# Convolution of the third block shared between the vector, scalar and Pool engines, with a reordered start-up

A Trainium2 kernel in raw Bass, reviewed for correctness before it was run.

## The reference

~~~python
import numpy as np
import jax
import jax.numpy as jnp
def _softmax(x, axis=-1):
    return jax.nn.softmax(x, axis=axis)
def _gelu(x):
    return jax.nn.gelu(x, approximate=True)
def _silu(x):
    return jax.nn.silu(x)
def _sigmoid(x):
    return jax.nn.sigmoid(x)
def _layernorm(x, axis=-1, eps=1e-05):
    m = jnp.mean(x, axis=axis, keepdims=True)
    v = jnp.var(x, axis=axis, keepdims=True)
    return (x - m) / jnp.sqrt(v + eps)
def _scatter_add(tgt, idx, src, axis=0):
    return tgt.at[idx].add(src)
def _segment_sum(src, seg, n):
    return jax.ops.segment_sum(src, seg, n)
kernel_name = 'mk_cond_resid_d2_seqx_r4_ea204d'
def setup_inputs(seed: int=0):
    np.random.seed(seed)
    _w = jnp.asarray
    def _rec_inputs():
        import jax
        import jax.numpy as jnp
        _rk = jax.random.key(seed)
        x = -0.000125 + 0.9999 * jax.random.normal(jax.random.fold_in(_rk, 1), (16, 256, 512), jnp.float32)
        _lenS = 256 - jax.random.randint(jax.random.fold_in(_rk, 7), (16,), 0, max(1, 256 // 4) + 1, jnp.int32)
        _lenS2 = 256 - jax.random.randint(jax.random.fold_in(_rk, 8), (16,), 0, max(1, 256 // 4) + 1, jnp.int32)
        cond_2048 = 0.000782532 + 0.100527 * jax.random.normal(jax.random.fold_in(_rk, 11), (16, 512), jnp.float32)
        return (x, cond_2048)
    x, cond_2048 = _rec_inputs()
    def _L0_cond_setup():
        import jax, jax.numpy as jnp
        import numpy as np
        key = jax.random.key(seed)
        k1, k2 = jax.random.split(key)
        B, T, C, K = (4, 1024, 512, 4)
        x = jax.random.normal(k1, (B, T, C), dtype=jnp.float32)
        w = jax.random.normal(k2, (K, 1, C), dtype=jnp.float32) * 0.1
        return {'x': x, 'w': w}
    _L0_cond_all = _L0_cond_setup()
    _L0_cond_in = {k: v for k, v in _L0_cond_all.items() if k in ()}
    del _L0_cond_all
    def _L1_cond_setup():
        import jax, jax.numpy as jnp
        import numpy as np
        B, T, D = (16, 128, 512)
        key = jax.random.key(seed)
        k0, k1, k2, k3 = jax.random.split(key, 4)
        scale = 1.0 / np.sqrt(D)
        return {'initial_state': jax.random.normal(k0, (B, D), jnp.float32), 'inputs': jax.random.normal(k1, (B, T, D), jnp.float32), 'W_ih': jax.random.normal(k2, (D, 3 * D), jnp.float32) * scale, 'W_hh': jax.random.normal(k3, (D, 3 * D), jnp.float32) * scale, 'b_ih': jnp.zeros((3 * D,), jnp.float32), 'b_hh': jnp.zeros((3 * D,), jnp.float32)}
    _L1_cond_all = _L1_cond_setup()
    _L1_cond_in = {k: v for k, v in _L1_cond_all.items() if k in ('W_ih', 'W_hh', 'b_ih', 'b_hh')}
    del _L1_cond_all
    return {'x': x, 'cond_2048': cond_2048, 'L1_cond_W_ih': _L1_cond_in['W_ih'], 'L1_cond_W_hh': _L1_cond_in['W_hh'], 'L1_cond_b_ih': _L1_cond_in['b_ih'], 'L1_cond_b_hh': _L1_cond_in['b_hh']}
def reference(x, cond_2048, L1_cond_W_ih, L1_cond_W_hh, L1_cond_b_ih, L1_cond_b_hh):
    import jax
    import jax.numpy as jnp
    def _L0_cond_ref(x, w):
        import jax, jax.numpy as jnp
        import numpy as np
        K = w.shape[0]
        C = x.shape[-1]
        y = jax.lax.conv_general_dilated(x, w, window_strides=(1,), padding=[(K - 1, 0)], dimension_numbers=('NHC', 'HIO', 'NHC'), feature_group_count=C)
        return y
    def _L1_cond_ref(initial_state, inputs, W_ih, W_hh, b_ih, b_hh):
        import jax, jax.numpy as jnp
        import numpy as np
        B, T, D = (16, 128, 512)
        def cell(h, x):
            gi = x @ W_ih + b_ih
            gh = h @ W_hh + b_hh
            i_r, i_z, i_n = jnp.split(gi, 3, axis=-1)
            h_r, h_z, h_n = jnp.split(gh, 3, axis=-1)
            r = jax.nn.sigmoid(i_r + h_r)
            z = jax.nn.sigmoid(i_z + h_z)
            n = jnp.tanh(i_n + r * h_n)
            h_new = (1.0 - z) * n + z * h
            return (h_new, h_new)
        xs = jnp.swapaxes(inputs, 0, 1)
        _, hs = jax.lax.scan(cell, initial_state, xs)
        return jnp.swapaxes(hs, 0, 1)
    x = x + _L0_cond_ref(x, cond_2048[:, None, :])
    x = x + _L1_cond_ref(cond_2048, x, L1_cond_W_ih, L1_cond_W_hh, L1_cond_b_ih, L1_cond_b_hh)
    return x
_drawn_inputs = setup_inputs
def setup_inputs(seed=0):
    import zlib
    import numpy as np
    out = dict(_drawn_inputs(seed))
    spreads = {'L1_cond_b_ih': (0.0, 0.1), 'L1_cond_b_hh': (0.0, 0.1)}
    factors = {}
    for name, (base, spread) in spreads.items():
        noise = np.random.default_rng([zlib.crc32(name.encode()), seed]).standard_normal(out[name].shape)
        drawn = base * np.exp(spread * noise) if base else spread * noise
        out[name] = jnp.asarray(drawn.astype(out[name].dtype))
    for name, factor in factors.items():
        out[name] = (out[name] * factor).astype(out[name].dtype)
    return out
~~~

## The kernel before

This version passed the check below.

~~~python
import concourse.bass as bass
from concourse import mybir
from contextlib import ExitStack
F32 = mybir.dt.float32
F32R = mybir.dt.float32r
ALU = mybir.AluOpType
ACT = mybir.ActivationFunctionType
P = 128
J, C, D = 4, 4, 32
B, T, F = 16, 256, 512
K = 16
R, Z, N = 0, 1, 2
CB = C * B
H = 2
CH = C // H
HB = CH * B
BLOCKS = [8, 8] + [16] * 15
STARTS = [sum(BLOCKS[:k]) for k in range(len(BLOCKS))]
NB = len(BLOCKS)
TB = max(BLOCKS)
LAP = 128
WARM = 60
WHOLE = 2
FIRST = 2
PROD = 4
AHEAD = 5
RING = 4
def build(nc, x, cond, w_ih, w_hh, b_ih, b_hh, out):
    assert sum(BLOCKS) == T and J * D == P
    ctx = ExitStack()
    with ctx:
        def sb(name, shape, dt=F32):
            return ctx.enter_context(nc.sbuf_tensor(name, shape, dt))
        def pb(name):
            return ctx.enter_context(nc.psum_tensor(name, [P, 512], F32))
        def sem(name):
            return ctx.enter_context(nc.semaphore(name))
        xs = sb("xs", [P, C, (K - 1 + LAP) * B])
        x1 = sb("x1", [P, RING, C, TB * B])
        xhi, xlo = (sb(n, [P, 2, C, TB * B], F32R) for n in ("xhi", "xlo"))
        whi, wlo = (sb(n, [P, C, 3 * C * P], F32R) for n in ("whi", "wlo"))
        wih = sb("wih", [P, C, 3 * C * P])
        whh = sb("whh", [P, C, 3 * F])
        prod = sb("prod", [P, PROD, max(BLOCKS[:FIRST]) * B])
        cnd = sb("cnd", [P, C, B])
        bih = sb("bih", [P, 3 * C])
        bhh = sb("bhh", [P, 3 * C])
        bsum = sb("bsum", [P, 3 * C])
        bhn = sb("bhn", [P, C, B])
        gates = sb("gates", [P, 2, TB, 4 * CB])
        rz = sb("rz", [P, H, 2, HB, 2])
        an = sb("an", [P, H, HB, 2])
        zcp = sb("zcp", [P, H, HB, 2])
        nzh = sb("nzh", [P, H, HB, 2])
        hp = sb("hp", [P, 2, CB, 2])
        gt = sb("gt", [P, H, 3 * CH, D])
        zeros = sb("zeros", [P, 512], mybir.dt.bfloat16)
        arg = sb("arg", [P, H, 2 * HB])
        pg = [pb(f"pg{f}") for f in range(H)]
        pgi = [pb(f"pgi{i}") for i in range(2)]
        pwarm = pb("pwarm")
        s_wih = [sem(f"s_wih{c}") for c in range(C)]
        s_whh, s_small, s_xl = sem("s_whh"), sem("s_small"), [sem(f"s_xl{k}") for k in range(NB)]
        s_out = [sem(f"s_out{k}") for k in range(NB)]
        s_init = sem("s_init")
        s_bias = sem("s_bias")
        s_cv = sem("s_cv")
        s_pr = sem("s_pr")
        s_pa = sem("s_pa")
        s_xhi = sem("s_xhi")
        s_xlo = sem("s_xlo")
        s_whi = sem("s_whi")
        s_wlo = sem("s_wlo")
        s_gi = sem("s_gi")
        s_ev = sem("s_ev")
        def halves(name):
            return [sem(f"{name}{f}") for f in range(H)]
        s_gh = halves("s_gh")
        s_trz = halves("s_trz")
        s_tn = halves("s_tn")
        s_u = halves("s_u")
        s_hn = halves("s_hn")
        s_rz = halves("s_rz")
        s_zc = halves("s_zc")
        s_zh = halves("s_zh")
        s_an = halves("s_an")
        s_n = halves("s_n")
        s_h = halves("s_h")
        s_o = sem("s_o")
        block = ctx.enter_context(nc.Block())
        def h_of(t, f=None):
            return hp[:, (t + 1) % 2, slice(None) if f is None else slice(f * HB, (f + 1) * HB), 1]
        def gi(k, i, f):
            return gates[:, k % 2, i, f * 2 * HB:(f + 1) * 2 * HB]
        def gin(k, i, a, n):
            at = 2 * CB + 2 * a
            if isinstance(i, slice):
                return gates[:, k % 2, i, at:at + 2 * n].rearrange("p t (n s) -> p t n s", s=2)
            return gates[:, k % 2, i, at:at + 2 * n].rearrange("p (n s) -> p n s", s=2)
        def pairs(a):
            return a.rearrange("p n s -> p (n s)")
        step_of = [(k, t - STARTS[k]) for k in range(NB) for t in range(STARTS[k], STARTS[k] + BLOCKS[k])]
        def conv_ops(k):
            if k < FIRST:
                return [(tap, c) for tap in range(K) for c in range(C - 1)]
            return [(tap, c) for two in (0, 2) for tap in range(K) for c in (two, two + 1)]
        CONVOLVED = [sum(len(conv_ops(m)) for m in range(k + 1)) for k in range(NB)]
        NU = 3 * C
        def share(total, window, t):
            a, b = window
            return range(total * min(max(t - a, 0), b - a) // (b - a), total * min(max(t + 1 - a, 0), b - a) // (b - a))
        CONV = {2: (0, 7), 3: (7, 15)} | {k: (STARTS[k] - 2 * TB, STARTS[k] - TB - 2) for k in range(4, NB)}
        SPLIT = {2: (5, 5, 7, 7), 3: (11, 12, 15, 15)}
        SPLIT |= {k: tuple(STARTS[k] - TB + d for d in (-8, -7, -2, -1)) for k in range(4, NB)}
        PRODUCT = {1: (0, STARTS[1]), 2: (8, STARTS[2])} | {k: (STARTS[k] - TB, STARTS[k]) for k in range(3, NB)}
        def parts(k):
            return 1 if k < WHOLE else 3
        def units_done(k, t):
            per = C * parts(k)
            return [q // per for q in share(NU * per, PRODUCT[k], t) if q % per == per - 1]
        @block.sync
        def _(sp):
            def store(k):
                a, n = STARTS[k], BLOCKS[k]
                sp.wait_ge(s_o, a + n)
                sp.dma_start(out[:, :, a * B:(a + n) * B], x1[:, k % RING, :, 0:n * B]).then_inc(s_out[k], 16)
            sp.dma_start(cnd[:, :, :], cond).then_inc(s_small, 16)
            sp.dma_start(bih[:, :], b_ih).then_inc(s_small, 16)
            sp.dma_start(bhh[:, :], b_hh).then_inc(s_small, 16)
            for k in range(NB):
                a, n = STARTS[k], BLOCKS[k]
                if k == 2:
                    sp.wait_ge(s_whh, 16)
                if a >= LAP:
                    sp.wait_ge(s_cv, CONVOLVED[STARTS.index(a - LAP + n)])
                before = K - 1 if a == LAP else 0
                at = K - 1 + a % LAP
                sp.dma_start(xs[:, :, (at - before) * B:(at + n) * B],
                             x[:, :, (a - before) * B:(a + n) * B]).then_inc(s_xl[k], 16)
                if k >= AHEAD:
                    store(k - AHEAD)
            for k in range(NB - AHEAD, NB):
                store(k)
            for k in range(NB):
                sp.wait_ge(s_out[k], 16)
        @block.gpsimd
        def _(pool):
            pool.memset(zeros[:, :], 0.0).then_inc(s_init, 1)
            pool.memset(xs[:, :, 0:(K - 1) * B], 0.0).then_inc(s_init, 1)
            pool.memset(rz[:, :, :, :, :], 0.0).then_inc(s_init, 1)
            pool.memset(zcp[:, :, :, :], 0.0).then_inc(s_init, 1)
            def xlo_of(k, c):
                pool.wait_ge(s_xhi, C * (k - WHOLE) + c + 1)
                n = BLOCKS[k] * B
                pool.tensor_tensor(xlo[:, k % 2, c, 0:n], x1[:, k % RING, c, 0:n],
                                   xhi[:, k % 2, c, 0:n].bitcast(F32), ALU.subtract).then_inc(s_xlo, 1)
            def wlo_of(q):
                c, at = q // 2, slice(q % 2 * 3 * F // 2, (q % 2 + 1) * 3 * F // 2)
                pool.wait_ge(s_whi, c + 1)
                pool.tensor_tensor(wlo[:, c, at], wih[:, c, at], whi[:, c, at].bitcast(F32),
                                   ALU.subtract).then_inc(s_wlo, 1)
            def add_taps(k):
                a, n = STARTS[k], BLOCKS[k]
                o = x1[:, k % RING, C - 1, 0:n * B]
                for tap in range(K):
                    v = K * k + tap
                    pool.wait_ge(s_pr, v + 1)
                    if tap:
                        pool.wait_ge(s_pa, v)
                    pool.tensor_tensor(o, o if tap else xs[:, C - 1, (K - 1 + a) * B:(K - 1 + a + n) * B],
                                       prod[:, v % PROD, 0:n * B], ALU.add).then_inc(s_pa, 1)
            pool.wait_ge(s_xl[0], 16)
            add_taps(0)
            wlo_of(0)
            wlo_of(1)
            pool.wait_ge(s_xl[1], 16)
            add_taps(1)
            def add_out(t):
                k, i = step_of[t]
                for f in range(H):
                    pool.wait_ge(s_h[f], t + 2)
                o = x1[:, k % RING, :, i * B:(i + 1) * B]
                pool.tensor_tensor(o, o, h_of(t).rearrange("p (c b) -> p c b", c=C), ALU.add).then_inc(s_o, 1)
            for t in range(T):
                for f in range(H):
                    pool.wait_ge(s_rz[f], t + 1)
                    pool.wait_ge(s_h[f], t + 1)
                    pool.tensor_tensor(nzh[:, f, :, 1], rz[:, f, 1, :, 1], h_of(t - 1, f),
                                       ALU.mult).then_inc(s_zh[f], 1)
                    if f == 0 and t:
                        add_out(t - 1)
                if t < 2 * C - 2:
                    wlo_of(2 + t)
                for m, steps in SPLIT.items():
                    for c in range(C):
                        if t == steps[c]:
                            xlo_of(m, c)
            add_out(T - 1)
        @block.tensor
        def _(pe):
            def product(k, q):
                n = BLOCKS[k] * B
                m = parts(k)
                u, c, part = q // (m * C), q // m % C, q % m
                v = NU * k + u
                if c == part == 0 and v >= 2:
                    pe.wait_ge(s_ev, v - 1)
                o = pgi[v % 2][:, 0:n]
                flags = {"start": c == part == 0, "stop": c == C - 1 and part == m - 1}
                if k < WHOLE:
                    if q == 0:
                        pe.wait_ge(s_cv, CONVOLVED[k])
                        pe.wait_ge(s_pa, K * (k + 1))
                    ins = pe.matmul(o, wih[:, c, u * P:(u + 1) * P], x1[:, k % RING, c, 0:n], **flags)
                else:
                    if q == 0:
                        pe.wait_ge(s_xlo, C * (k - WHOLE + 1))
                        pe.wait_ge(s_wlo, 2 * C)
                    w, xx = ((wlo, xhi), (whi, xlo), (whi, xhi))[part]
                    ins = pe.matmul(o, w[:, c, u * P:(u + 1) * P], xx[:, k % 2, c, 0:n], **flags)
                if flags["stop"]:
                    ins.then_inc(s_gi, 1)
            pe.wait_ge(s_init, 4)
            for _ in range(WARM):
                pe.matmul(pwarm[:, :], zeros[:, 0:P], zeros[:, :], start=True, stop=True)
            for c in range(C):
                pe.wait_ge(s_wih[c], 16)
            for q in range(NU * C):
                product(0, q)
            def recur(f, c):
                for j in range(J):
                    m = pe.matmul(pg[f][D * j:D * j + B, 0:3 * CH * D].rearrange("p (g n) -> p g n", g=3),
                                  hp[:, t % 2, B * c:B * (c + 1), 1],
                                  whh[:, c, :].rearrange("p (g j f n) -> p j f g n", g=3, j=J, f=H)[:, j, f],
                                  start=c == 0, stop=c == C - 1)
                return m
            pe.wait_ge(s_whh, 16)
            pe.wait_ge(s_bias, 10)
            for t in range(T):
                pe.wait_ge(s_h[0], t + 1)
                recur(0, 0)
                recur(0, 1)
                recur(1, 0)
                pe.wait_ge(s_h[1], t + 1)
                recur(0, 2)
                recur(0, 3).then_inc(s_gh[0], 1)
                recur(1, 1)
                recur(1, 2)
                recur(1, 3).then_inc(s_gh[1], 1)
                k, _ = step_of[t]
                if k + 1 < NB:
                    for q in share(NU * C * parts(k + 1), PRODUCT[k + 1], t):
                        product(k + 1, q)
        @block.scalar
        def _(act):
            act.wait_ge(s_xl[0], 16)
            for c in range(C):
                act.dma_start(wih[:, c, :], w_ih[:, c, :]).then_inc(s_wih[c], 16)
            act.dma_start(whh[:, :, :], w_hh).then_inc(s_whh, 16)
            def xhi_of(k, c):
                act.wait_ge(s_cv, CONVOLVED[k - 1] + conv_ops(k).index((K - 1, c)) + 1)
                if k >= WHOLE + 2:
                    act.wait_ge(s_gi, NU * (k - 1))
                n = BLOCKS[k] * B
                act.activation(xhi[:, k % 2, c, 0:n], x1[:, k % RING, c, 0:n], ACT.Copy).then_inc(s_xhi, 1)
            def whi_of(c):
                act.wait_ge(s_wih[c], 16)
                act.activation(whi[:, c, :], wih[:, c, :], ACT.Copy).then_inc(s_whi, 1)
            def tap_product(k, tap):
                v, a, n = K * k + tap, STARTS[k], BLOCKS[k]
                act.wait_ge(s_xl[k], 16)
                if v >= PROD:
                    act.wait_ge(s_pa, v - PROD + 1)
                act.activation(prod[:, v % PROD, 0:n * B], xs[:, C - 1, (a + tap) * B:(a + tap + n) * B], ACT.Copy,
                               scale=cnd[:, C - 1, tap:tap + 1]).then_inc(s_pr, 1)
            act.wait_ge(s_small, 48)
            act.wait_ge(s_init, 4)
            for tap in range(K):
                tap_product(0, tap)
            whi_of(0)
            whi_of(1)
            act.wait_ge(s_bias, 10)
            def copy(k, u):
                n = BLOCKS[k] * B
                v = NU * k + u
                g, c = divmod(u, C)
                act.wait_ge(s_gi, v + 1)
                if g == N:
                    o = gin(k, slice(0, BLOCKS[k]), c * B, B)[:, :, :, 1]
                else:
                    o = gi(k, slice(0, BLOCKS[k]), c // CH)[:, :, (g * CH + c % CH) * B:(g * CH + c % CH + 1) * B]
                act.activation(o, pgi[v % 2][:, 0:n].rearrange("p (t b) -> p t b", b=B), ACT.Identity, bias=bsum[:, u:u + 1]).then_inc(s_ev, 1)
            for u in range(NU):
                for tap in range(K * u // NU, K * (u + 1) // NU):
                    tap_product(1, tap)
                copy(0, u)
            whi_of(2)
            whi_of(3)
            for t in range(T):
                k, i = step_of[t]
                for f in range(H):
                    act.wait_ge(s_u[f], t + 1)
                    act.activation(rz[:, f, :, :, 1], arg[:, f, :].rearrange("p (g n) -> p g n", g=2),
                                   ACT.Sigmoid).then_inc(s_rz[f], 1)
                    act.activation(zcp[:, f, :, 1], arg[:, f, HB:], ACT.Sigmoid, scale=-1.0).then_inc(s_zc[f], 1)
                    act.wait_ge(s_an[f], t + 1)
                    act.activation(nzh[:, f, :, 0], an[:, f, :, 1], ACT.Tanh).then_inc(s_n[f], 1)
                for m, steps in SPLIT.items():
                    for c in range(C):
                        if t == steps[c]:
                            xhi_of(m, c)
                if k + 1 < NB:
                    for u in units_done(k + 1, t):
                        copy(k + 1, u)
        @block.vector
        def _(dve):
            def conv(k, q):
                a, n = STARTS[k] % LAP, BLOCKS[k]
                ops = conv_ops(k)
                tap, c = ops[q]
                if q == 0:
                    dve.wait_ge(s_xl[k], 16)
                    if k >= RING:
                        dve.wait_ge(s_out[k - RING], 16)
                if tap:
                    dve.wait_ge(s_cv, CONVOLVED[k] - len(ops) + ops.index((tap - 1, c)) + 1)
                o = x1[:, k % RING, c, 0:n * B]
                add = o if tap else xs[:, c, (K - 1 + a) * B:(K - 1 + a + n) * B]
                dve.scalar_tensor_tensor(o, xs[:, c, (a + tap) * B:(a + tap + n) * B], cnd[:, c, tap:tap + 1],
                                         add, ALU.mult, ALU.add).then_inc(s_cv, 1)
            def transpose_rz(f):
                n = 2 * CH * D
                dve.wait_ge(s_gh[f], t + 1)
                dve.transpose(gt[:, f, 0:2 * CH, :].rearrange("p c r -> p (c r)"),
                              pg[f][:, 0:n]).then_inc(s_trz[f], 1)
            def transpose_n(f):
                n = 2 * CH * D
                dve.transpose(gt[:, f, 2 * CH:, :].rearrange("p c r -> p (c r)"),
                              pg[f][:, n:n + CH * D]).then_inc(s_tn[f], 1)
            def args_rz(f):
                dve.wait_ge(s_trz[f], t + 1)
                dve.tensor_tensor(arg[:, f, :].rearrange("p (c b) -> p c b", b=B), gt[:, f, 0:2 * CH, 0:B],
                                  gi(k, i, f).rearrange("p (c b) -> p c b", b=B),
                                  ALU.add).then_inc(s_u[f], 1)
            def bias_n(f):
                dve.wait_ge(s_tn[f], t + 1)
                dve.tensor_tensor(gin(k, i, f * HB, HB)[:, :, 0].rearrange("p (c b) -> p c b", c=CH),
                                  gt[:, f, 2 * CH:, 0:B], bhn[:, f * CH:(f + 1) * CH, :],
                                  ALU.add).then_inc(s_hn[f], 1)
            def scan_n(f):
                dve.wait_ge(s_hn[f], t + 1)
                dve.wait_ge(s_rz[f], t + 1)
                dve.tensor_tensor_scan(pairs(an[:, f]), pairs(rz[:, f, 0]),
                                       pairs(gin(k, i, f * HB, HB)),
                                       0.0, ALU.mult, ALU.add).then_inc(s_an[f], 1)
            def scan_h(f):
                dve.wait_ge(s_zc[f], t + 1)
                dve.wait_ge(s_zh[f], t + 1)
                dve.wait_ge(s_n[f], t + 1)
                if t:
                    dve.wait_ge(s_o, t - 1)
                dve.tensor_tensor_scan(pairs(hp[:, (t + 1) % 2, f * HB:(f + 1) * HB, :]),
                                       pairs(zcp[:, f]), pairs(nzh[:, f]),
                                       0.0, ALU.mult, ALU.add).then_inc(s_h[f], 1)
            dve.wait_ge(s_small, 48)
            for f in range(H):
                dve.memset(pg[f][:, :], 0.0).then_inc(s_bias, 1)
            dve.tensor_tensor(bsum[:, 0:2 * C], bih[:, 0:2 * C], bhh[:, 0:2 * C], ALU.add).then_inc(s_bias, 1)
            dve.tensor_copy(bsum[:, 2 * C:], bih[:, 2 * C:]).then_inc(s_bias, 1)
            dve.memset(bhn[:, :, :], 0.0).then_inc(s_bias, 1)
            dve.wait_ge(s_bias, 5)
            for c in range(C):
                dve.tensor_scalar(bhn[:, c, :], bhn[:, c, :], bhh[:, 2 * C + c:2 * C + c + 1], None,
                                  ALU.add).then_inc(s_bias, 1)
            dve.memset(an[:, :, :, :], 0.0).then_inc(s_bias, 1)
            dve.wait_ge(s_init, 4)
            for f in range(H):
                dve.tensor_copy(h_of(-1, f).rearrange("p (c b) -> p c b", c=CH),
                                cnd[:, f * CH:(f + 1) * CH, :]).then_inc(s_h[f], 1)
            for k in range(FIRST):
                for q in range(len(conv_ops(k))):
                    conv(k, q)
            for t in range(T):
                k, i = step_of[t]
                todo = [(m, q) for m in CONV for q in share(len(conv_ops(m)), CONV[m], t)]
                todo.reverse()
                def fill(n):
                    for _ in range(min(n, len(todo))):
                        conv(*todo.pop())
                if i == 0:
                    dve.wait_ge(s_ev, NU * (k + 1))
                transpose_rz(0)
                transpose_n(0)
                args_rz(0)
                bias_n(0)
                fill(1)
                scan_n(0)
                transpose_rz(1)
                transpose_n(1)
                args_rz(1)
                scan_h(0)
                bias_n(1)
                scan_n(1)
                fill(1)
                scan_h(1)
                fill(len(todo))
def kernel(x, cond_2048, L1_cond_W_ih, L1_cond_W_hh, L1_cond_b_ih, L1_cond_b_hh):
    import numpy as np
    import concourse.bacc as bacc
    from concourse.bass_utils import run_bass_kernel_spmd
    def rows(a):
        return np.ascontiguousarray(np.asarray(a).reshape(J, C, D, -1).transpose(0, 2, 1, 3).reshape(P, C, -1))
    def bias(b):
        return np.ascontiguousarray(np.asarray(b).reshape(3, J, C, D).transpose(1, 3, 0, 2).reshape(P, 3 * C))
    w_ih = rows(L1_cond_W_ih).reshape(P, C, 3, J, C, D).transpose(0, 1, 2, 4, 3, 5).reshape(P, C, 3 * C, P)
    arrays = {
        "x": rows(np.asarray(x).transpose(2, 1, 0).reshape(F, T * B)),
        "cond": rows(np.asarray(cond_2048).T),
        "w_ih": np.ascontiguousarray(w_ih),
        "w_hh": rows(L1_cond_W_hh),
        "b_ih": bias(L1_cond_b_ih),
        "b_hh": bias(L1_cond_b_hh),
    }
    nc = bacc.Bacc("TRN2", target_bir_lowering=False, num_devices=1)
    args = [nc.dram_tensor(n, a.shape, F32, kind="ExternalInput").ap() for n, a in arrays.items()]
    out = nc.dram_tensor("out", (P, C, T * B), F32, kind="ExternalOutput").ap()
    build(nc, *args, out)
    r = run_bass_kernel_spmd(nc, [arrays], core_ids=[0])
    got = r.results[0]["out"].reshape(J, D, C, T, B).transpose(4, 3, 0, 2, 1)
    return np.ascontiguousarray(got.reshape(B, T, F))
~~~

## The change

The depthwise convolution of block 2 puts load on VectorE in the first recurrent steps. The change moves its last channel group to the path that blocks 0 and 1 already use: ScalarE forms each tap product and GpSimd adds it, a few taps per step. It also lets the warm-up matmuls start as soon as their zeros are written. VectorE now convolves block 0 before it prepares the biases, so the first input product can start earlier.

~~~diff
--- before.py
+++ after.py
@@ -21,8 +21,9 @@
 LAP = 128
 WARM = 60
 WHOLE = 2
 FIRST = 2
+HELPED = 3
 PROD = 4
 AHEAD = 5
 RING = 4
 def build(nc, x, cond, w_ih, w_hh, b_ih, b_hh, out):
@@ -40,9 +41,9 @@
         xhi, xlo = (sb(n, [P, 2, C, TB * B], F32R) for n in ("xhi", "xlo"))
         whi, wlo = (sb(n, [P, C, 3 * C * P], F32R) for n in ("whi", "wlo"))
         wih = sb("wih", [P, C, 3 * C * P])
         whh = sb("whh", [P, C, 3 * F])
-        prod = sb("prod", [P, PROD, max(BLOCKS[:FIRST]) * B])
+        prod = sb("prod", [P, PROD, TB * B])
         cnd = sb("cnd", [P, C, B])
         bih = sb("bih", [P, 3 * C])
         bhh = sb("bhh", [P, 3 * C])
         bsum = sb("bsum", [P, 3 * C])
@@ -53,15 +54,17 @@
         zcp = sb("zcp", [P, H, HB, 2])
         nzh = sb("nzh", [P, H, HB, 2])
         hp = sb("hp", [P, 2, CB, 2])
         gt = sb("gt", [P, H, 3 * CH, D])
+        arg = sb("arg", [P, H, 2 * HB])
         zeros = sb("zeros", [P, 512], mybir.dt.bfloat16)
-        arg = sb("arg", [P, H, 2 * HB])
         pg = [pb(f"pg{f}") for f in range(H)]
         pgi = [pb(f"pgi{i}") for i in range(2)]
         pwarm = pb("pwarm")
         s_wih = [sem(f"s_wih{c}") for c in range(C)]
-        s_whh, s_small, s_xl = sem("s_whh"), sem("s_small"), [sem(f"s_xl{k}") for k in range(NB)]
+        s_whh = sem("s_whh")
+        s_small = sem("s_small")
+        s_xl = [sem(f"s_xl{k}") for k in range(NB)]
         s_out = [sem(f"s_out{k}") for k in range(NB)]
         s_init = sem("s_init")
         s_bias = sem("s_bias")
         s_cv = sem("s_cv")
@@ -100,18 +103,18 @@
         def pairs(a):
             return a.rearrange("p n s -> p (n s)")
         step_of = [(k, t - STARTS[k]) for k in range(NB) for t in range(STARTS[k], STARTS[k] + BLOCKS[k])]
         def conv_ops(k):
-            if k < FIRST:
+            if k < HELPED:
                 return [(tap, c) for tap in range(K) for c in range(C - 1)]
             return [(tap, c) for two in (0, 2) for tap in range(K) for c in (two, two + 1)]
         CONVOLVED = [sum(len(conv_ops(m)) for m in range(k + 1)) for k in range(NB)]
         NU = 3 * C
         def share(total, window, t):
             a, b = window
             return range(total * min(max(t - a, 0), b - a) // (b - a), total * min(max(t + 1 - a, 0), b - a) // (b - a))
         CONV = {2: (0, 7), 3: (7, 15)} | {k: (STARTS[k] - 2 * TB, STARTS[k] - TB - 2) for k in range(4, NB)}
-        SPLIT = {2: (5, 5, 7, 7), 3: (11, 12, 15, 15)}
+        SPLIT = {2: (7, 7, 7, 7), 3: (11, 12, 15, 15)}
         SPLIT |= {k: tuple(STARTS[k] - TB + d for d in (-8, -7, -2, -1)) for k in range(4, NB)}
         PRODUCT = {1: (0, STARTS[1]), 2: (8, STARTS[2])} | {k: (STARTS[k] - TB, STARTS[k]) for k in range(3, NB)}
         def parts(k):
             return 1 if k < WHOLE else 3
@@ -158,24 +161,24 @@
                 c, at = q // 2, slice(q % 2 * 3 * F // 2, (q % 2 + 1) * 3 * F // 2)
                 pool.wait_ge(s_whi, c + 1)
                 pool.tensor_tensor(wlo[:, c, at], wih[:, c, at], whi[:, c, at].bitcast(F32),
                                    ALU.subtract).then_inc(s_wlo, 1)
-            def add_taps(k):
-                a, n = STARTS[k], BLOCKS[k]
+            def add_tap(k, tap):
+                v, a, n = K * k + tap, STARTS[k], BLOCKS[k]
                 o = x1[:, k % RING, C - 1, 0:n * B]
-                for tap in range(K):
-                    v = K * k + tap
-                    pool.wait_ge(s_pr, v + 1)
-                    if tap:
-                        pool.wait_ge(s_pa, v)
-                    pool.tensor_tensor(o, o if tap else xs[:, C - 1, (K - 1 + a) * B:(K - 1 + a + n) * B],
-                                       prod[:, v % PROD, 0:n * B], ALU.add).then_inc(s_pa, 1)
-            pool.wait_ge(s_xl[0], 16)
-            add_taps(0)
+                pool.wait_ge(s_pr, v + 1)
+                if tap:
+                    pool.wait_ge(s_pa, v)
+                else:
+                    pool.wait_ge(s_xl[k], 16)
+                pool.tensor_tensor(o, o if tap else xs[:, C - 1, (K - 1 + a) * B:(K - 1 + a + n) * B],
+                                   prod[:, v % PROD, 0:n * B], ALU.add).then_inc(s_pa, 1)
+            for tap in range(K):
+                add_tap(0, tap)
             wlo_of(0)
             wlo_of(1)
-            pool.wait_ge(s_xl[1], 16)
-            add_taps(1)
+            for tap in range(K):
+                add_tap(1, tap)
             def add_out(t):
                 k, i = step_of[t]
                 for f in range(H):
                     pool.wait_ge(s_h[f], t + 2)
@@ -190,8 +193,11 @@
                     if f == 0 and t:
                         add_out(t - 1)
                 if t < 2 * C - 2:
                     wlo_of(2 + t)
+                for m in range(FIRST, HELPED):
+                    for tap in share(K, CONV[m], t):
+                        add_tap(m, tap)
                 for m, steps in SPLIT.items():
                     for c in range(C):
                         if t == steps[c]:
                             xlo_of(m, c)
@@ -219,9 +225,9 @@
                     w, xx = ((wlo, xhi), (whi, xlo), (whi, xhi))[part]
                     ins = pe.matmul(o, w[:, c, u * P:(u + 1) * P], xx[:, k % 2, c, 0:n], **flags)
                 if flags["stop"]:
                     ins.then_inc(s_gi, 1)
-            pe.wait_ge(s_init, 4)
+            pe.wait_ge(s_init, 1)
             for _ in range(WARM):
                 pe.matmul(pwarm[:, :], zeros[:, 0:P], zeros[:, :], start=True, stop=True)
             for c in range(C):
                 pe.wait_ge(s_wih[c], 16)
@@ -257,9 +263,12 @@
             for c in range(C):
                 act.dma_start(wih[:, c, :], w_ih[:, c, :]).then_inc(s_wih[c], 16)
             act.dma_start(whh[:, :, :], w_hh).then_inc(s_whh, 16)
             def xhi_of(k, c):
-                act.wait_ge(s_cv, CONVOLVED[k - 1] + conv_ops(k).index((K - 1, c)) + 1)
+                if k < HELPED and c == C - 1:
+                    act.wait_ge(s_pa, K * (k + 1))
+                else:
+                    act.wait_ge(s_cv, CONVOLVED[k - 1] + conv_ops(k).index((K - 1, c)) + 1)
                 if k >= WHOLE + 2:
                     act.wait_ge(s_gi, NU * (k - 1))
                 n = BLOCKS[k] * B
                 act.activation(xhi[:, k % 2, c, 0:n], x1[:, k % RING, c, 0:n], ACT.Copy).then_inc(s_xhi, 1)
@@ -272,15 +281,8 @@
                 if v >= PROD:
                     act.wait_ge(s_pa, v - PROD + 1)
                 act.activation(prod[:, v % PROD, 0:n * B], xs[:, C - 1, (a + tap) * B:(a + tap + n) * B], ACT.Copy,
                                scale=cnd[:, C - 1, tap:tap + 1]).then_inc(s_pr, 1)
-            act.wait_ge(s_small, 48)
-            act.wait_ge(s_init, 4)
-            for tap in range(K):
-                tap_product(0, tap)
-            whi_of(0)
-            whi_of(1)
-            act.wait_ge(s_bias, 10)
             def copy(k, u):
                 n = BLOCKS[k] * B
                 v = NU * k + u
                 g, c = divmod(u, C)
@@ -288,9 +290,17 @@
                 if g == N:
                     o = gin(k, slice(0, BLOCKS[k]), c * B, B)[:, :, :, 1]
                 else:
                     o = gi(k, slice(0, BLOCKS[k]), c // CH)[:, :, (g * CH + c % CH) * B:(g * CH + c % CH + 1) * B]
-                act.activation(o, pgi[v % 2][:, 0:n].rearrange("p (t b) -> p t b", b=B), ACT.Identity, bias=bsum[:, u:u + 1]).then_inc(s_ev, 1)
+                act.activation(o, pgi[v % 2][:, 0:n].rearrange("p (t b) -> p t b", b=B), ACT.Identity,
+                               bias=bsum[:, u:u + 1]).then_inc(s_ev, 1)
+            act.wait_ge(s_small, 48)
+            act.wait_ge(s_init, 4)
+            for tap in range(K):
+                tap_product(0, tap)
+            whi_of(0)
+            whi_of(1)
+            act.wait_ge(s_bias, 10)
             for u in range(NU):
                 for tap in range(K * u // NU, K * (u + 1) // NU):
                     tap_product(1, tap)
                 copy(0, u)
@@ -304,8 +314,11 @@
                                    ACT.Sigmoid).then_inc(s_rz[f], 1)
                     act.activation(zcp[:, f, :, 1], arg[:, f, HB:], ACT.Sigmoid, scale=-1.0).then_inc(s_zc[f], 1)
                     act.wait_ge(s_an[f], t + 1)
                     act.activation(nzh[:, f, :, 0], an[:, f, :, 1], ACT.Tanh).then_inc(s_n[f], 1)
+                for m in range(FIRST, HELPED):
+                    for tap in share(K, CONV[m], t):
+                        tap_product(m, tap)
                 for m, steps in SPLIT.items():
                     for c in range(C):
                         if t == steps[c]:
                             xhi_of(m, c)
@@ -356,31 +369,32 @@
             def scan_h(f):
                 dve.wait_ge(s_zc[f], t + 1)
                 dve.wait_ge(s_zh[f], t + 1)
                 dve.wait_ge(s_n[f], t + 1)
-                if t:
+                if t > 1:
                     dve.wait_ge(s_o, t - 1)
                 dve.tensor_tensor_scan(pairs(hp[:, (t + 1) % 2, f * HB:(f + 1) * HB, :]),
                                        pairs(zcp[:, f]), pairs(nzh[:, f]),
                                        0.0, ALU.mult, ALU.add).then_inc(s_h[f], 1)
-            dve.wait_ge(s_small, 48)
             for f in range(H):
                 dve.memset(pg[f][:, :], 0.0).then_inc(s_bias, 1)
+            dve.memset(an[:, :, :, :], 0.0).then_inc(s_bias, 1)
+            dve.memset(bhn[:, :, :], 0.0).then_inc(s_bias, 1)
+            dve.wait_ge(s_small, 48)
+            dve.wait_ge(s_init, 4)
+            for q in range(len(conv_ops(0))):
+                conv(0, q)
             dve.tensor_tensor(bsum[:, 0:2 * C], bih[:, 0:2 * C], bhh[:, 0:2 * C], ALU.add).then_inc(s_bias, 1)
             dve.tensor_copy(bsum[:, 2 * C:], bih[:, 2 * C:]).then_inc(s_bias, 1)
-            dve.memset(bhn[:, :, :], 0.0).then_inc(s_bias, 1)
-            dve.wait_ge(s_bias, 5)
+            dve.wait_ge(s_bias, 4)
             for c in range(C):
                 dve.tensor_scalar(bhn[:, c, :], bhn[:, c, :], bhh[:, 2 * C + c:2 * C + c + 1], None,
                                   ALU.add).then_inc(s_bias, 1)
-            dve.memset(an[:, :, :, :], 0.0).then_inc(s_bias, 1)
-            dve.wait_ge(s_init, 4)
             for f in range(H):
                 dve.tensor_copy(h_of(-1, f).rearrange("p (c b) -> p c b", c=CH),
                                 cnd[:, f * CH:(f + 1) * CH, :]).then_inc(s_h[f], 1)
-            for k in range(FIRST):
-                for q in range(len(conv_ops(k))):
-                    conv(k, q)
+            for q in range(len(conv_ops(1))):
+                conv(1, q)
             for t in range(T):
                 k, i = step_of[t]
                 todo = [(m, q) for m in CONV for q in share(len(conv_ops(m)), CONV[m], t)]
                 todo.reverse()
@@ -403,8 +417,9 @@
                 scan_n(1)
                 fill(1)
                 scan_h(1)
                 fill(len(todo))
+    return nc
 def kernel(x, cond_2048, L1_cond_W_ih, L1_cond_W_hh, L1_cond_b_ih, L1_cond_b_hh):
     import numpy as np
     import concourse.bacc as bacc
     from concourse.bass_utils import run_bass_kernel_spmd
~~~

## The check

The check is the build for the chip, then a run in the instruction-level simulator with its race detector on. The run must end, and the outputs must be finite and agree with the reference within bounds. The ways it can end:

A. it passes
B. a data race: two accesses to the same memory (SBUF, PSUM or DRAM) that nothing orders, a PSUM bank conflict among them
C. a semaphore race: a wait that different increments can meet, or an increment or clear that is not ordered with a wait and can change what the wait sees
D. deadlock or hang: instructions wait on each other for ever, whether the build finds the cycle, the simulator stops, or the run times out
E. NaN or inf turns up in an output or on the way
F. wrong values: finite, but they differ from the reference by more than the check allows
G. a read of memory that was never written or still holds another tile's data, or an access out of bounds
H. the build refuses the kernel: no space, an operand or instruction that the hardware rules do not allow, or a check of the builder such as low-precision accumulation
I. the chip stops the program with an error

## The review, before the run

**xs, the wrapping input buffer (least trusted).** ScalarE now reads columns 16 to 46 of `xs` for block 2 during steps 0 to 6, and Pool reads columns 31 to 46 at tap 0. The load at a=128 (k=9) overwrites columns 0 to 30. Its explicit wait, `sp.wait_ge(s_cv, CONVOLVED[...])`, counts only VectorE work, so it no longer covers the last channel group.

What closes the gap is the sync engine's program order. `store(3)` is issued at k=8 and waits `s_o >= 48`. Pool's `add_out(47)` comes after `add_tap(2, 15)`, which waited `s_pr >= 48`, so all ScalarE reads are done. Pool's own read at tap 0 is closed by tap 1's `s_pa` wait. The load at a=144 comes later still.

**prod.** It grows to `TB * B` = 256 columns, which is what block 2 writes. Slot `v % 4` is rewritten only after `s_pa >= v - 3`, so add v-4 has finished. Pool reads after `s_pr >= v + 1`. For v=32 the wait is `s_pa >= 29`, which block 1 meets.

**Tap schedule and deadlock.** `share(16, (0, 7), t)` gives 2, 2, 2, 3, 2, 2, 3 taps, 16 in all, on both engines. With four slots, ScalarE's taps in a step need adds only from earlier steps; at t=6, v=47 needs add 43, from t=5. Pool's adds in step t need ScalarE's tail of the same step, which does not wait on them. Pool signals `s_zh` for both halves first, so VectorE can finish the step. No cycle found.

**x1 slot 2, channel 3.** Pool is the only convolution writer, starting from `xs` at tap 0, and each later tap waits `s_pa >= v`. `xhi_of(2, 3)` waits `s_pa >= 48`. `xlo_of(2, 3)` then waits `s_xhi >= 4`, which also orders the later `add_out(16)`. The slot's next user, block 6, waits `s_out[2]`.

**s_cv counts.** `conv_ops(2)` now has 48 entries, and `CONVOLVED` is built from the same function. The same-channel wait looks three operations back. VectorE's last operation for block 2 falls at t=6, and all four splits happen at t=7. PE first uses them at t=8 behind `s_xlo >= 4` and `s_wlo >= 8`; the last low-weight half is made at t=5.

**Start-up counts.** `s_bias` gets 2 PSUM memsets, `an`, `bhn`, 2 for `bsum` and 4 for `bhn`, which makes 10. `dve.wait_ge(s_bias, 4)` covers the `bhn` memset, the fourth increment. Two later increments may be in flight, but they come from the same in-order engine, the pattern `s_cv` already uses.

`pe.wait_ge(s_init, 1)` covers `zeros`, Pool's first memset, and PE reads none of the other three buffers. The passing version already relied on ordered Pool increments: PE waits `s_pa >= 16` while Pool may be running block 1's tap 0. VectorE waits `s_init >= 4` before `conv(0)` reads the zero pad.

**Start-up order.** `conv(0)` depends on DMAs and `s_init` only, so ScalarE's `s_bias >= 10` wait can be met. `h_of(-1)` is still written before its `s_h` increment. `if t > 1` drops only a wait for zero.

**Loads.** `add_tap` waits `s_xl[k]` at tap 0 and `tap_product` waits it at every tap. Columns from blocks 0 and 1 were waited for earlier.

**SBUF space.** The tensors sum to 211,856 bytes per partition, 2,048 more than before. The Trainium skill's SBUF page gives about 208 KiB usable, which is 212,992. That leaves about 1.1 KiB: tight, but it fits even with small padding.

**PSUM and numerics.** There are still five banks. The earlier memsets of `pg` touch different banks from the warm-up's `pwarm`. Block 2's last channel group rounds the product before the add, as blocks 0 and 1 do.

Chances: A 90%, B 3%, C 2%, D 1%, E 0.5%, F 1%, G 0.5%, H 1.5%, I 0.5%.

Forecast: A

## The result

The version passed the check.

## Which parts matter

Each of these was run through the same check:

- the change without its part at lines 162 to 223 (from `def add_taps(k):`) of the kernel before: deadlocked ("DeadlockException: Deadlock detected! / simulate(): machine quiescent with 45 timeline(s) still parked — deadlock: /   core 0 I-14124: parked on SemWait { wait: SyncWait { sync_type: semaphore, id: 144, ant_name: Some("s_pa"), wait_mode: sem_ge_imm, wait_value: Some(33), wait_reg: None }, receive_overhead_ns: 8 }")
- the change without its part at lines 261 to 292 (from `act.wait_ge(s_cv, CONVOLVED[k - 1] + conv_ops(k).index((K - 1, c)) + 1`) of the kernel before: was refused by the build ("ValueError: (15, 3) is not in list /   line 438, in kernel: build(nc, *args, out) /   line 260, in build: @block.scalar")
- the change without its part at lines 308 to 371 (from `for m, steps in SPLIT.items():`) of the kernel before: failed with a data race ("RaceCondition: Single-core race (core 0) / READ(xs) without proper synchronization with prior op WRITE(xs) which is Pool instruction #6, but this READ is only synchronized with Pool instructions through #4. / Prior Instruction I-135 :  PL Memset out=[dt.float32@xs_set:[[9152, 128], [2288, 4], [1, 240]]] mode=Const constant=0  update:S[s_init]++1")

## Why

The change passes because every count that lost channel 3 of block 2 was either moved to the new path or is covered by another order.

**Taps and adds pair up.** ScalarE and Pool both run `for tap in share(K, CONV[m], t)`, giving 2, 2, 2, 3, 2, 2, 3 taps over steps 0 to 6. ScalarE's `act.wait_ge(s_pa, v - PROD + 1)` therefore only needs adds from earlier steps; at step 6, v=47 needs `s_pa >= 44`, met by Pool at step 5. Pool reads behind `pool.wait_ge(s_pr, v + 1)`.

The run without lines 162 to 223 shows the pairing is needed. In that version Pool's code adds blocks 0 and 1 before its step loop and nothing for block 2, so `s_pa` stops at 32. In ScalarE's code, `tap_product(2, 4)` follows the activations of step 2 and has v=36, so it waits for 33. That is the value in the message, and no other wait on `s_pa` in that version has it. No instruction is left to raise it.

**Channel 3's split.** `conv_ops(2)` no longer lists channel 3, so `xhi_of(2, 3)` takes `act.wait_ge(s_pa, K * (k + 1))`, which is 48. The run without lines 261 to 292 was refused with `(15, 3) is not in list`: the old lookup has no entry for it.

**The zero pad.** VectorE now reaches `conv(0, 0)` earlier, behind the moved `dve.wait_ge(s_init, 4)`. The run without lines 308 to 371 raced on a read of `xs` against Pool's memset of 240 elements per channel, which is 15 columns of 16. By the line numbers, that version loses VectorE's wait at both places: the old one is deleted further down, and the new one is left out. The message does not name the reading engine. ScalarE keeps its own wait. By the same line numbers that version also has no `conv(0, q)`, so VectorE's first read of `xs` is `conv(1, 0)`, columns 8 to 15, which fits.

**The split steps.** `SPLIT` for block 2 moved from `(5, 5, 7, 7)` to `(7, 7, 7, 7)`. With one list of three channels, tap 15 of channel 0 is operation 45, so `xhi_of(2, 0)` waits `s_cv >= 142`. Left at step 5, ScalarE would wait there after that step's activations. VectorE, in step 6, has reached only 138 when `scan_n(0)` waits for `s_rz[0]` of step 6, which ScalarE has not yet made. That would deadlock (not run).

**Reuse of `xs`.** The load at a=128 waits `s_cv` for VectorE only. ScalarE's and Pool's reads for block 2 are closed by other waits, carried along by program order: `store(3)`, issued just before, waits `s_o >= 48`; `add_out(47)` follows `add_tap(2, 15)` on Pool, which waited `s_pr >= 48` and `s_pa >= 47`. The cover depends on `AHEAD`: at 9 or more no store would come before this load; no such version was run.

**Sizes and counts.** `prod` must hold `TB * B` = 256 columns; the old 128 would be overrun (not run). `s_bias` still reaches 10, and `dve.wait_ge(s_bias, 4)` ends at the `bhn` memset, the fourth increment. PE's `s_init >= 1` covers `zeros`, the first memset.

**What is not settled.** Each left-out part bundles several edits. No run isolates `s_init >= 1`, `if t > 1`, the new `s_bias` count, or the `xs` cover. That they hold rests on the code and on the full version's pass.

## On a chip

A simulator pass does not show that moving the taps saves time on a chip. The Trainium skill's page "SBUF — State Buffer" says a VectorE instruction with two SBUF inputs contends with a GpSimd instruction that reads SBUF, and here Pool's adds run beside VectorE's scans and convolutions. Nothing shown measures this, or compares results on a chip.

## The review in hindsight

The review was right. Its deciding step was to notice that the explicit wait on the `xs` load "no longer covers the last channel group" and then to find the cover elsewhere: `store(3)`, `s_o >= 48`, `add_out(47)` after `add_tap(2, 15)`. It also counted the taps per step and the slot reuse with numbers. The run without Pool's adds then stopped at an `s_pa` wait of 33, the value that same formula gives for the fifth tap of block 2.

One place was left thin. The review states that "all four splits happen at t=7" and that VectorE's last operation falls at t=6, but does not say why the old steps could not stay. Counting the wait of 142 against the 138 reached before `scan_n(0)` of step 6 would have shown the move off step 5 to be required rather than cosmetic. This does not affect the forecast, since the version under review has the later steps.

## What to carry to other kernels

When work moves from one engine to another, list every wait that counted the old engine's increments: lookups into its operation list, reuse of its input buffer, and the step at which a consumer waits for its result. The runs here show three ways to leave one behind: a missing partner deadlocks, a stale lookup fails the build, and a lost start-up wait becomes a race. Where an explicit wait no longer covers a reader, find the chain of waits that does, since program order alone does not show that an earlier instruction has finished, and note which constant it depends on.
